# A change to a kernel

A Trainium2 kernel in raw Bass. Each change is traced through the code before it is run; then its result is given, and at the end why.

## The inputs

The reference program's inputs, by name, type and shape:

~~~text
L0_attn_hidden_states: float32 [4, 512, 512]
L0_attn_q_weight: float32 [512, 512]
L0_attn_q_scale: float32 [512]
L0_attn_k_weight: float32 [128, 512]
L0_attn_k_scale: float32 [128]
L0_attn_v_weight: float32 [128, 512]
L0_attn_v_scale: float32 [128]
L0_attn_o_weight: float32 [512, 512]
L0_attn_o_scale: float32 [512]
L0_ffn_w1: float32 [1792, 512]
L0_ffn_mean_w1: float32 [1792, 512]
L0_ffn_w2: float32 [512, 1792]
L0_ffn_mean_w2: float32 [512, 1792]
L0_ffn_w3: float32 [1792, 512]
L0_ffn_mean_w3: float32 [1792, 512]
~~~

## The kernel

This version passes the check below. Parts that the changes do not touch are left out, as marked.

~~~python
import numpy as np
import concourse.bass as bass
from concourse import mybir
from contextlib import ExitStack
FP32 = mybir.dt.float32
FP32R = mybir.dt.float32r
BF16 = mybir.dt.bfloat16
I32 = mybir.dt.int32
ALU = mybir.AluOpType
ACT = mybir.ActivationFunctionType
AX = mybir.AxisListType
P = 128
BATCH, SEQ, HID = 4, 512, 512
HEADS, KV_HEADS = 32, 8
HEAD_DIM = HID // HEADS
REP = HEADS // KV_HEADS
GROUPS = BATCH * KV_HEADS
INTER = 1792
KT = HID // P
TT = SEQ // P
NT = BATCH * TT
IT = INTER // P
QT, KTILE, VTILE, OT = 0, 4, 5, 6
WTILES = 10
# ... lines 25 to 27 left out
GUARD = 1e6
# ... lines 29 to 31 left out
def positive(eng, sem, value):
    if not isinstance(value, int) or value > 0:
        eng.wait_ge(sem, value)
def settle(eng):
    eng.nop(nofuse=True)
class Chain:
    def __init__(self, eng, sem):
        self.eng, self.sem, self.base, self.k, self.saved = eng, sem, 0, 0, 0
    def link(self, ins):
        ins.then_inc(self.sem, 1)
        self.k += 1
        self.eng.wait_ge(self.sem, self.base + self.k)
    def enter(self, i, per):
        self.saved, self.per = self.base + self.k, per
        self.base, self.k = self.saved + i * per, 0
    def leave(self, times):
        assert self.k == self.per, (self.k, self.per)
        self.base, self.k = self.saved + times * self.per, 0
def decoder_layer(nc, x, q_w, q_s, k_w, k_s, v_w, v_s, o_w, o_s, w1, m1, w2, m2, w3, m3, out):
    ctx = ExitStack()
    def sem(name):
        return ctx.enter_context(nc.semaphore(name))
    def sems(name, n):
        return [sem(f"{name}{i}") for i in range(n)]
    def region(scope):
        return lambda name, shape, dt=FP32: scope.enter_context(nc.sbuf_tensor(name, shape, dt))
    q_dram = nc.dram_tensor("q_parts", [GROUPS, 2, HEAD_DIM, REP, SEQ], FP32, kind="Internal").ap()
    k_dram = nc.dram_tensor("k_stack", [GROUPS, 4 * HEAD_DIM, SEQ], FP32, kind="Internal").ap()
    fac_dram = nc.dram_tensor("factors", [2, WTILES, P], FP32, kind="Internal").ap()
    att_dram = nc.dram_tensor("attended", [GROUPS // 4, TT, P, 4 * 64], FP32, kind="Internal").ap()
    x1_dram = nc.dram_tensor("residual", [NT, P, HID], FP32, kind="Internal").ap()
    keep = region(ctx)
    ident = keep("ident", [P, P])
# ... lines 65 to 79 stand in the diff
        scl = sb("scl", [P, WTILES])
        wstat = sb("wstat", [P, 6, WTILES])
        stats = sb("stats", [P, NT, 6])
# ... lines 83 to 89 stand in the diff
        q_hi = sb("q_hi", [P, 5, SEQ], FP32R)
# ... lines 91 to 98 stand in the diff
        k_slot = [sb(f"k_slot{s}", [STACK, SEQ], FP32R) for s in range(4)]
        v_slot = [sb(f"v_slot{s}", [P, TT, 32]) for s in range(2)]
        probs = [sb(f"probs{s}", [P, REP, SEQ]) for s in range(2)]
        nmx = [sb(f"nmx{s}", [P, REP * TT]) for s in range(2)]
        shift = [sb(f"shift{s}", [REP * TT, 2, P], FP32R) for s in range(2)]
# ... lines 104 to 129 stand in the diff
        mn = [sb(f"mn{p}", [P, 3, HID]) for p in range(2)]
        sg = [sb(f"sg{p}", [P, 3, HID]) for p in range(2)]
        dsum = sb("dsum", [P, 3, IT])
        dtot = sb("dtot", [P, 3])
# ... lines 134 to 149 stand in the diff
    w_in = sems("w_in", 3)
    scl_in = sem("scl_in")
# ... lines 152 to 157 left out
    fac_in = sem("fac_in")
# ... lines 159 to 161 left out
    xn_ok = sems("xn_ok", 2)
    xT_ok = sems("xT_ok", 2)
    xh_ok = sems("xh_ok", 2)
    xl_ok = sems("xl_ok", 2)
# ... lines 166 to 169 left out
    ql_ok = sem("ql_ok")
    part_out = sems("part_out", 5)
# ... lines 172 to 179 stand in the diff
    vs_ok = sem("vs_ok")
    s_mm = sem("s_mm")
# ... lines 182 to 185 left out
    shift_in = sems("shift_in", 4)
# ... lines 187 to 190 left out
    uT_ok = sem("uT_ok")
    rec_ok = sem("rec_ok")
# ... lines 193 to 198 stand in the diff
    o_mm = sem("o_mm")
# ... lines 200 to 236 stand in the diff
    @block.sync
    def _(sp):
        for b in range(BATCH):
            sp.dma_start(x_sb[:, b * TT:(b + 1) * TT, :],
                         x[b].rearrange("(t p) c -> p t c", p=P)).then_inc(x_in[b], 16)
        sp.wait_ge(wstat_ok, 3)
# ... lines 243 to 251 stand in the diff
                for m in range(5):
                    for part, (src, ready) in enumerate(((q_hi, qh_ok), (q_lo, ql_ok))):
                        sp.wait_ge(ready, 5 * b + m + 1)
                        if m < 4:
                            for half_tile in range(2):
                                g = 8 * b + 2 * m + half_tile
                                dst = q_dram[bass.ds(g, 1), part].rearrange("o d j t -> (o j) d t")
                                rows = src[64 * half_tile:64 * half_tile + 64, m, :].bitcast(FP32)
                                sp.dma_start(dst, rows).then_inc(part_out[m], 16)
                        else:
                            for copy in range(2):
                                r = (2 * part + copy) * HEAD_DIM
                                dst = k_dram[bass.ds(8 * b, 8), r:r + HEAD_DIM, :]
                                sp.dma_start(dst, src[:, m, :].bitcast(FP32)).then_inc(part_out[m], 16)
        for m in range(5):
            sp.wait_ge(part_out[m], BATCH * 64)
        sp.wait_ge(v_ok, BATCH)
        sp.wait_ge(slot_init, 14)
        def load_group(g, s):
# ... lines 271 to 274 left out
            sp.dma_start(k_slot[s][0:SHIFT_ROW].bitcast(FP32),
                         k_dram[bass.ds(g, 1)].rearrange("o r t -> (o r) t")).then_inc(slot_in[s], 16)
        def load_shift(g, s):
            for part, ready in enumerate((sh_hi, sh_lo)):
                sp.wait_ge(ready, g + 1)
                sp.dma_start(q_slot[s][SHIFT_ROW + part:SHIFT_ROW + part + 1].bitcast(FP32).rearrange("o j (t c) -> o (j t) c", c=P),
                             shift[s % 2][:, part, :].bitcast(FP32)).then_inc(shift_in[s], 16)
        def store_att(i, s):
            sp.wait_ge(att_ok, 4 * i + s + 1)
# ... lines 284 to 288 left out
        def sp_steps(i, first=False, last=False):
            for s in range(4):
                g = 4 * i + s
                if not (last and s > 0):
                    positive(sp, t_mm, 16 * g)
# ... lines 294 to 296 left out
                if not (first and s == 0):
                    store_att(*((i, s - 1) if s else (i - 1, 3)))
        sp_steps(0, first=True)
        with sp.Fori(1, GROUPS // 4 - 1) as i:
            sp_steps(i)
        sp_steps(GROUPS // 4 - 1, last=True)
# ... lines 303 to 317 stand in the diff
                    e = 2 * i + p
                    sp.wait_ge(tile_done[p], 3 * (lap * (IT // 2) + i))
                    for k, (w, m) in enumerate(((w1, m1), (w3, m3))):
                        sp.dma_start(wn[p][:, k, :], w[bass.ds(e * P, P), :]).then_inc(wn_in[p], 16)
                        sp.dma_start(mn[p][:, k, :], m[bass.ds(e * P, P), :]).then_inc(wn_in[p], 16)
                    for w, dst in ((w2, wn), (m2, mn)):
# ... lines 324 to 338 stand in the diff
        pool.wait_ge(const_ok, 1)
        nc.gpsimd.affine_select(out=ident[:], in_=ident[:], compare_op=ALU.not_equal, fill=1.0, base=0,
                                pattern=[[-1, P]], channel_multiplier=1).then_inc(const_ok, 1)
        pool.wait_ge(const_ok, 2)
        nc.gpsimd.tensor_copy(ident16[:], ident[:]).then_inc(const_ok, 1)
# ... lines 344 to 346 left out
        pool.wait_ge(stat_ch, 2 * NT + 1)
# ... lines 348 to 356 left out
        pool.wait_ge(v_ok, BATCH)
        for m in range(5):
            pool.wait_ge(part_out[m], BATCH * 64)
# ... lines 360 to 364 left out
        def fill_values(g, s):
            settle(pool)
            nc.gpsimd.tensor_copy(v_slot[s][:, :, 0:HEAD_DIM],
                                  v_sb[:, bass.ds(g, 1), :, :].rearrange("p o t d -> p (o t) d")).then_inc(vs_ok, 1)
# ... lines 369 to 371 left out
        def pool_steps(base, first=False, last=False):
# ... lines 373 to 383 left out
                        fill_values(g + 1, (s + 1) % 2)
        pool_steps(0, first=True)
# ... lines 386 to 412 stand in the diff
        for src, t0, tiles in ((q_s, QT, 4), (k_s, KTILE, 1), (v_s, VTILE, 1), (o_s, OT, 4)):
            act.dma_start(scl[:, t0:t0 + tiles], src.rearrange("(t p) -> p t", p=P),
                          allow_slow_non_contiguous=True).then_inc(scl_in, 16)
        act.wait_ge(wstat_ok, 1)
        for m in range(WTILES):
# ... lines 418 to 420 left out
        with act.Fori(0, 2) as i:
            for p in range(2):
                b = 2 * i + p
                for kt in range(KT):
# ... lines 425 to 427 left out
                    nc.scalar.activation(xh[p][:, kt, :], BANK[kt], ACT.Copy).then_inc(xh_ok[p], 1)
# ... lines 429 to 436 left out
        act.wait_ge(v_ok, BATCH)
        def act_steps(base, first=False, last=False):
# ... lines 439 to 449 left out
        def copy_u(g):
            act.wait_ge(pv_mm, 4 * g + 4)
            positive(act, uT_ok, g)
            nc.scalar.activation(u_sb[:], BANK[6], ACT.Copy).then_inc(u_ok, 1)
        act_steps(0, first=True)
        with act.Fori(1, GROUPS // 4 - 1) as i:
            act_steps(4 * i)
        act_steps(GROUPS - 4, last=True)
# ... lines 458 to 472 stand in the diff
                act.wait_ge(wT_mm[p], 3 * i)
                nc.scalar.activation(sg[p][:], wn[p][:], ACT.Sign).then_inc(sg_ok[p], 1)
            for p in range(2):
                for k, dst in enumerate((w1T, w3T, w2T)):
# ... lines 477 to 502 stand in the diff
            dve.wait_ge(w_in[n], (16, 32, 16)[n])
            chain.link(v.tensor_reduce(wstat[:, 0, t0:t0 + tiles], w_nat[:, t0:t0 + tiles, :], AX.X, ALU.add,
                                       apply_absolute_value=True))
        chain.link(v.tensor_scalar(wstat[:, 1, :], wstat[:, 0, :], 1.0 / HID, 1e-8, ALU.mult, ALU.max))
        v.reciprocal(wstat[:, 2, :], wstat[:, 1, :]).then_inc(wstat_ok, 1)
        dve.wait_ge(scl_in, 64)
        chain.link(v.tensor_tensor(wstat[:, 5, :], wstat[:, 1, :], scl[:], ALU.mult))
        v.tensor_scalar(wstat[:, 3, :], wstat[:, 5, :], -FLT_MAX, FLT_MAX, ALU.max, ALU.min).then_inc(wstat_ok, 1)
        chain.link(v.tensor_scalar(wstat[:, 0, :], wstat[:, 5, :], 0.0, 0.0, ALU.mult, ALU.is_equal))
        v.tensor_scalar(wstat[:, 4, :], wstat[:, 0, :], -1.0, 1.0, ALU.mult, ALU.add).then_inc(wstat_ok, 1)
        for t in range(NT):
            dve.wait_ge(x_in[t // TT], 16)
            v.bn_stats(stats[:, t, :], x_sb[:, t, :]).then_inc(stat_ch, 1)
        for t in range(NT):
            dve.wait_ge(stat_ch, NT)
            v.bn_aggr(mv[:, t, :], stats[:, t, :]).then_inc(stat_ch, 1)
        dve.wait_ge(stat_ch, 2 * NT)
        v.tensor_scalar(ve[:], mv[:, :, 1], EPS, None, ALU.add).then_inc(stat_ch, 1)
        for m in range(WTILES):
            dve.wait_ge(sgnT_ok, m + 1)
            dst = signs[:, :, m * P:(m + 1) * P] if m < OT else signs_o[:, :, (m - OT) * P:(m - OT + 1) * P]
# ... lines 524 to 530 stand in the diff
                dve.wait_ge(xT_ok[p], 4 * i)
                v.tensor_scalar(xn[p][:, t, :], x_sb[:, bass.ds(tile, 1), :].rearrange("p o c -> p (o c)"),
# ... lines 533 to 539 stand in the diff
                for kt in range(KT):
                    dve.wait_ge(xh_ok[p], 4 * i + kt + 1)
                    v.tensor_tensor(xl[p][:, kt, :], BANK[kt], xh[p][:, kt, :].bitcast(FP32),
                                    ALU.subtract).then_inc(xl_ok[p], 1)
            for p in range(2):
                b = 2 * i + p
                for m in range(5):
# ... lines 547 to 551 left out
                    v.tensor_scalar(g_alt[:], y, GUARD, -GUARD, ALU.min, ALU.max)
                    chain.link(v.tensor_scalar(g_mask[:], y, wstat[:, 4, m:m + 1], 0.0, ALU.mult, ALU.is_equal))
                    settle(dve)
# ... lines 555 to 572 stand in the diff
                last.then_inc(v_ok, 1)
            chain.leave(2)
        for m in range(5):
            dve.wait_ge(part_out[m], BATCH * 64)
# ... lines 577 to 589 left out
        def split_shift(g, s, reused):
# ... lines 591 to 593 left out
            src = BANK[7][0:REP * TT, 0:P]
            v.tensor_scalar(shift[s % 2][:, 0, :], src, -SHIFT_MAX, SHIFT_MAX, ALU.max, ALU.min).then_inc(sh_hi, 1)
            dve.wait_ge(sh_hi, g + 1)
            v.scalar_tensor_tensor(shift[s % 2][:, 1, :], src, -SHIFT_MAX, shift[s % 2][:, 0, :].bitcast(FP32),
                                   ALU.max, ALU.subtract).then_inc(sh_lo, 1)
        def normalise(g, s, reused):
# ... lines 600 to 605 left out
            v.tensor_tensor(att[s % 2][:].rearrange("p t (j d) -> p (t j) d", d=HEAD_DIM), u[:, :, 0:HEAD_DIM],
                            u_rec[:].unsqueeze(2).to_broadcast([P, REP * TT, HEAD_DIM]), ALU.mult
                            ).then_inc(att_ok, 1)
        def dve_steps(i, first=False, last=False):
# ... lines 610 to 628 left out
        dve_steps(0, first=True)
        with dve.Fori(1, GROUPS // 4 - 1) as i:
            dve_steps(i)
        dve_steps(GROUPS // 4 - 1, last=True)
# ... lines 633 to 673 stand in the diff
                v.tensor_reduce(dsum[:, :, bass.ds(2 * i + p, 1)], wn[p][:], AX.X, ALU.add,
                                apply_absolute_value=True).then_inc(tile_done[p], 3)
        for p in range(2):
            dve.wait_ge(tile_done[p], 3 * (IT // 2))
        v.tensor_reduce(dtot[:], dsum[:], AX.X, ALU.add).then_inc(dtot_ok, 1)
        dve.wait_ge(ctot_mm, 1)
        v.tensor_scalar(coeff[:], BANK[7][:, 0:3], 1.0 / (INTER * HID), None, ALU.mult).then_inc(coeff_ok, 1)
        dve.wait_ge(coeff_ok, 1)
        with dve.Fori(0, IT // 2) as i:
            for p in range(2):
                dve.wait_ge(sg_ok[p], i + 1)
# ... lines 685 to 718 stand in the diff
            pe.wait_ge(sgn_ok, m + 1)
            positive(pe, signs_ok, m - 3)
            for kt in range(KT):
                last = tr(BANK[m % 4].bitcast(BF16)[:, kt * P:(kt + 1) * P], w_sgn[:, m, kt * P:(kt + 1) * P], ident16[:])
            last.then_inc(sgnT_ok, 1)
        pe.wait_ge(signs_ok, WTILES)
        with pe.Fori(0, 2) as i:
# ... lines 726 to 732 left out
            for p in range(2):
# ... lines 734 to 742 left out
                pe.wait_ge(vy_ok, b)
# ... lines 744 to 750 left out
        pe.wait_ge(v_ok, BATCH)
# ... lines 752 to 763 left out
        def transpose_maxima(g, s, before):
            pe.wait_ge(s_max, 8 * g + 8)
            positive(pe, att_ok, before)
            tr(BANK[7][0:REP * TT, 0:P], nmx[s % 2][:], ident[:]).then_inc(mT_ok, 1)
# ... lines 768 to 789 left out
        def pe_steps(i, first=False, last=False):
            for s in range(4):
                g = 4 * i + s
                for kt in range(TT):
# ... lines 794 to 804 left out
                    if kt == 2 and last and s == 3:
                        pe.wait_ge(att_ok, g - 1)
# ... lines 807 to 812 left out
        pe_steps(0, first=True)
        with pe.Fori(1, GROUPS // 4 - 1) as i:
            pe_steps(i)
        pe_steps(GROUPS // 4 - 1, last=True)
# ... lines 817 to 846 stand in the diff
                for k in range(3):
                    pe.wait_ge(tile_done[p], 3 * (IT // 2) + 3 * i + k + 1)
                    for t in range(TT):
                        last = tr(BANK[3 * p + k][:, t * P:(t + 1) * P], sg[p][:, k, t * P:(t + 1) * P], ident[:])
                    last.then_inc(wT_mm[p], 1)
        for p in range(2):
            pe.wait_ge(wT_ok[p], 3 * (IT // 2))
        pe.wait_ge(coeff_ok, 1)
        def three(o, lhs_hi, lhs_lo, rhs_hi, rhs_lo, first, final):
# ... lines 856 to 890 stand in the diff
        "L0_ffn_w1", "L0_ffn_mean_w1", "L0_ffn_w2", "L0_ffn_mean_w2", "L0_ffn_w3", "L0_ffn_mean_w3"]
_OUTS = [((BATCH, SEQ, HID), "float32")]
# ... lines 893 to 909 left out
~~~

## The check

Each version is built for the chip and then run in the instruction-level simulator with its race detector on. The run must end, and the outputs must be finite and agree with the reference within bounds. A version can fail by a data race, a semaphore race, a deadlock, NaN or inf, wrong values, a read of memory that it has not written, or a refusal by the build. The simulator fills memory that was never written with NaN and refuses most reads of bytes that still belong to an earlier tile. The race detector takes semaphore waits and drains, with what follows from them, as order. Queue order serves between TensorE's matmuls and transposes, except in the row-tile case below; on another engine it does not order a compute instruction's write after an earlier compute instruction's read, whatever the distance. It also counts as data races, when nothing orders them, two engines on one PSUM bank and 32-partition quadrant, reads included; two matmuls from different row tiles of one tiling mode into one bank and quadrant; and two Pool instructions in which different Q7 cores both read or both write the same 16 partitions, the cores being counted from each operand's start partition. A wait on an engine's compute instruction covers its earlier compute instructions. Most reads of SBUF or PSUM bytes last written under another tensor's name are refused, padding included.

## Change 1, to the kernel above

~~~diff
--- before.py
+++ after.py
@@ -65,15 +65,14 @@
     ident16 = keep("ident16", [P, P], BF16)
     half = keep("minus_half", [P, NT])
     ones = keep("ones", [P, P])
-    x2T = keep("x2T", [P, NT, SEQ])
+    signs_o = keep("signs_o", [P, KT, HID], FP32R)
+    fac_row = keep("fac_row", [P, 2, WTILES - VTILE, P])
     until_c = ExitStack()
     mid = region(until_c)
-    signs_o = mid("signs_o", [P, KT, HID], FP32R)
-    fac_row = mid("fac_row", [P, 2, WTILES, P])
-    x_sb = mid("x_sb", [P, NT, HID])
     v_sb = mid("v_sb", [P, GROUPS, TT, HEAD_DIM])
     with ExitStack() as scope:
         sb = region(scope)
+        x_sb = sb("x_sb", [P, NT, HID])
         w_nat = sb("w_nat", [P, WTILES, HID])
         w_sgn = sb("w_sgn", [P, WTILES, HID], BF16)
         signs = sb("signs_qkv", [P, KT, BIT_IN], FP32R)
@@ -83,7 +82,7 @@
         mv = sb("mv", [P, NT, 2])
         ve = sb("ve", [P, NT])
         rstd = sb("rstd", [P, NT])
-        xn = [x2T[:, TT * p:TT * p + TT, :] for p in range(2)]
+        xn = [sb(f"xn{p}", [P, TT, HID]) for p in range(2)]
         xh = [sb(f"xh{p}", [P, KT, SEQ], FP32R) for p in range(2)]
         xl = [sb(f"xl{p}", [P, KT, SEQ], FP32R) for p in range(2)]
         yq = [w_nat[:, 5 * p:5 * p + 5, :] for p in range(2)]
@@ -91,8 +90,7 @@
         q_lo = sb("q_lo", [P, 5, SEQ], FP32R)
         g_mask = sb("g_mask", [P, SEQ], I32)
         g_alt = sb("g_alt", [P, SEQ])
-        vy = x2T[:, 2 * TT, :].rearrange("p (t c) -> p t c", c=P)
-        vz = sb("vz", [P, TT, P])
+        vy = sb("vy", [P, TT, P])
     with ExitStack() as scope:
         sb = region(scope)
         q_slot = [sb(f"q_slot{s}", [STACK, REP, SEQ], FP32R) for s in range(4)]
@@ -104,26 +102,24 @@
         u_sb = sb("u_sb", [P, SEQ])
         u_rec = sb("u_rec", [P, REP * TT])
         att = [sb(f"att{s}", [P, TT, 64]) for s in range(2)]
-    with ExitStack() as scope:
-        sb = region(scope)
-        an = [sb(f"an{p}", [P, TT, HID]) for p in range(1)]
-        ah = [sb(f"ah{p}", [P, KT, SEQ], FP32R) for p in range(1)]
-        al = [sb(f"al{p}", [P, KT, SEQ], FP32R) for p in range(1)]
-        oy = [sb(f"oy{p}", [P, SEQ]) for p in range(1)]
-        o_mask = sb("o_mask", [P, SEQ], I32)
-        o_alt = sb("o_alt", [P, SEQ])
-        oz = sb("oz", [P, SEQ])
-        x1 = sb("x1", [P, TT, HID])
-        st2 = sb("st2", [P, TT, 6])
-        mv2 = sb("mv2", [P, TT, 2])
-        ve2 = sb("ve2", [P, TT])
-        rstd2 = sb("rstd2", [P, TT])
-        xn2 = sb("xn2", [P, TT, HID])
     until_c.close()
     late = region(ctx)
     w1T = late("w1T", [P, IT, HID])
     w3T = late("w3T", [P, IT, HID])
     w2T = late("w2T", [P, IT, HID])
+    fxh = late("fxh", [P, KT, SEQ], FP32R)
+    fxl = late("fxl", [P, KT, SEQ], FP32R)
+    an = late("an", [P, TT, HID])
+    ah = late("ah", [P, KT, SEQ], FP32R)
+    al = late("al", [P, KT, SEQ], FP32R)
+    x1 = late("x1", [P, TT, HID])
+    oy = late("oy", [P, SEQ])
+    o_mask = late("o_mask", [P, SEQ], I32)
+    o_alt = late("o_alt", [P, SEQ])
+    st2 = late("st2", [P, TT, 6])
+    mv2 = late("mv2", [P, TT, 2])
+    ve2 = late("ve2", [P, TT])
+    rstd2 = late("rstd2", [P, TT])
     with ExitStack() as scope:
         sb = region(scope)
         wn = [sb(f"wn{p}", [P, 3, HID]) for p in range(2)]
@@ -134,16 +130,14 @@
         coeff = sb("coeff", [P, 3])
     with ExitStack() as scope:
         sb = region(scope)
-        wh = [sb(f"wh{p}", [P, 3, HID], FP32R) for p in range(2)]
-        wl = [sb(f"wl{p}", [P, 3, HID], FP32R) for p in range(2)]
-        fxh = sb("fxh", [P, KT, SEQ], FP32R)
-        fxl = sb("fxl", [P, KT, SEQ], FP32R)
-        gate = [sb(f"gate{p}", [P, SEQ]) for p in range(2)]
-        hid = [sb(f"hid{p}", [P, SEQ]) for p in range(2)]
+        wh = [sb(f"wh{p}", [P, 2, HID], FP32R) for p in range(2)]
+        wl = [sb(f"wl{p}", [P, 2, HID], FP32R) for p in range(2)]
+        dh = [sb(f"dh{p}", [P, HID], FP32R) for p in range(2)]
+        dl = [sb(f"dl{p}", [P, HID], FP32R) for p in range(2)]
+        gate = sb("gate", [P, SEQ])
         hh = [sb(f"hh{p}", [P, SEQ], FP32R) for p in range(2)]
         hl = [sb(f"hl{p}", [P, SEQ], FP32R) for p in range(2)]
-        x1r = sb("x1r", [P, TT, HID])
-        ob = [sb(f"ob{p}", [P, HID]) for p in range(2)]
+        res = [sb(f"res{p}", [P, HID]) for p in range(2)]
     psum = ctx.enter_context(nc.psum_tensor("psum", [P, 8, 512], FP32))
     BANK = [psum[:, i, :] for i in range(8)]
     x_in = sems("x_in", BATCH)
@@ -172,8 +166,6 @@
     v_mm = sems("v_mm", 2)
     vy_ok = sem("vy_ok")
     v_ok = sem("v_ok")
-    def w_source(m):
-        return {0: q_w, 1: q_w, 2: q_w, 3: q_w, 4: k_w, 5: v_w}.get(m, o_w)
     slot_in = sems("slot_in", 4)
     cleared = sem("cleared")
     slot_init = sem("slot_init")
@@ -193,6 +185,7 @@
     att_ok = sem("att_ok")
     att_out = sems("att_out", 2)
     an_in = sem("an_in")
+    x_again = sem("x_again")
     aT_ok = sem("aT_ok")
     ah_ok = sem("ah_ok")
     al_ok = sem("al_ok")
@@ -200,37 +193,41 @@
     oy_ok = sem("oy_ok")
     x1_ok = sem("x1_ok")
     x1_out = sem("x1_out")
+    c_ch = sem("c_ch")
     ve2_ok = sem("ve2_ok")
     rstd2_ok = sem("rstd2_ok")
     xn2_ok = sem("xn2_ok")
     x2T_mm = sem("x2T_mm")
-    x2T_ok = sem("x2T_ok")
-    c_ch = sem("c_ch")
+    fxh_ok = sem("fxh_ok")
+    fxl_ok = sem("fxl_ok")
     wn_in = sems("wn_in", 2)
     d_ok = sems("d_ok", 2)
+    tile_done = sems("tile_done", 2)
     dtot_ok = sem("dtot_ok")
     ctot_mm = sem("ctot_mm")
     coeff_ok = sem("coeff_ok")
     sg_ok = sems("sg_ok", 2)
-    tile_done = sems("tile_done", 2)
     wT_mm = sems("wT_mm", 2)
     wT_ok = sems("wT_ok", 2)
-    fxh_ok = sem("fxh_ok")
-    fxl_ok = sem("fxl_ok")
-    wh_a = sems("wh_a", 2)
-    wh_p = sems("wh_p", 2)
-    wl_ok = sems("wl_ok", 2)
-    g_mm = sems("g_mm", 2)
-    u_mm = sems("u_mm", 2)
-    silu_ok = sems("silu_ok", 2)
-    h_ok = sems("h_ok", 2)
-    hh_ok = sems("hh_ok", 2)
-    hl_ok = sems("hl_ok", 2)
-    d_mm = sems("d_mm", 2)
-    x1r_in = sem("x1r_in")
-    ob_ok = sem("ob_ok")
+    wh_ok = sem("wh_ok")
+    wl_ok = sem("wl_ok")
+    dh_ok = sem("dh_ok")
+    dl_ok = sem("dl_ok")
+    g_mm = sem("g_mm")
+    u_mm = sem("u_mm")
+    silu_ok = sem("silu_ok")
+    h_ok = sem("h_ok")
+    hh_ok = sem("hh_ok")
+    hl_ok = sem("hl_ok")
+    d_mm = sem("d_mm")
+    res_in = sems("res_in", 2)
+    res_ok = sem("res_ok")
     out_done = sems("out_done", 2)
     LAST_G = GROUPS - 1
+    GATE, UP, DOWN = 0, 1, 2
+    NORM_BANK = (6, 7, GATE, UP)
+    NORM_STEP = KT + TT
+    CREDIT = 2
     S_AHEAD = 14
     S_USES = GROUPS * 8
     block = ctx.enter_context(nc.Block())
@@ -243,9 +240,10 @@
         sp.dma_start(fac_dram.rearrange("a w p -> p a w"), wstat[:, 3:5, :],
                      allow_slow_non_contiguous=True).then_inc(fac_out, 16)
         sp.wait_ge(fac_out, 16)
-        sp.dma_start(fac_row[:].rearrange("p a w c -> p (a w c)"),
-                     fac_dram.rearrange("a w p -> (a w p)").unsqueeze(0).to_broadcast([P, 2 * WTILES * P])
-                     ).then_inc(fac_in, 16)
+        for a in range(2):
+            sp.dma_start(fac_row[:, a].rearrange("p w c -> p (w c)"),
+                         fac_dram[a, VTILE:].rearrange("w p -> (w p)").unsqueeze(0).to_broadcast([P, (WTILES - VTILE) * P])
+                         ).then_inc(fac_in, 16)
         with sp.Fori(0, 2) as i:
             for p in range(2):
                 b = 2 * i + p
@@ -303,15 +301,18 @@
         store_att(GROUPS // 4 - 1, 3)
         for s in range(2):
             sp.wait_ge(att_out[s], 16 * GROUPS // 2)
-        with sp.Fori(0, BATCH) as b:
-            sp.wait_ge(aT_ok, 4 * b)
+        def load_batch(b):
+            settle(sp)
             for part in range(2):
-                sp.dma_start(an[0][:, :, 256 * part:256 * part + 256],
+                sp.dma_start(an[:, :, 256 * part:256 * part + 256],
                              att_dram[bass.ds(2 * b + part, 1)].rearrange("o t p c -> (o p) t c")).then_inc(an_in, 16)
+            sp.dma_start(x1[:], x[bass.ds(b, 1)].rearrange("o (t p) c -> (o p) t c", p=P)).then_inc(x_again, 16)
+        def store_residual(b):
             sp.wait_ge(x1_ok, 4 * (b + 1))
+            settle(sp)
             sp.dma_start(x1_dram[bass.ds(4 * b, 4)].rearrange("t p c -> p t c"), x1[:]).then_inc(x1_out, 16)
-        sp.wait_ge(x2T_ok, NT)
-        sp.wait_ge(x1_out, 16 * BATCH)
+        load_batch(0)
+        store_residual(0)
         with sp.Fori(0, 2) as lap:
             with sp.Fori(0, IT // 2) as i:
                 for p in range(2):
@@ -324,15 +325,40 @@
                         sp.dma_start(dst[p][:, 2, :].rearrange("p (t c) -> p t c", c=P),
                                      w[:, bass.ds(e * P, P)].rearrange("(t p) c -> p t c", p=P)
                                      ).then_inc(wn_in[p], 16)
-        with sp.Fori(0, BATCH) as b:
-            sp.wait_ge(ob_ok, 4 * b)
-            sp.dma_start(x1r[:], x1_dram[bass.ds(4 * b, 4)].rearrange("t p c -> p t c")).then_inc(x1r_in, 16)
+        def finish_batch(b):
+            def load_res(t):
+                settle(sp)
+                sp.dma_start(res[t % 2][:], x1_dram[bass.ds(4 * b + t, 1)].rearrange("o p c -> (o p) c")
+                             ).then_inc(res_in[t % 2], 16)
+            sp.wait_ge(x1_out, 16 * (b + 1))
+            settle(sp)
+            load_res(0)
+            load_res(1)
             for t in range(TT):
-                sp.wait_ge(ob_ok, 4 * b + t + 1)
+                sp.wait_ge(res_ok, CREDIT + 4 * b + t + 1)
+                settle(sp)
                 sp.dma_start(out[bass.ds(b, 1), t * P:(t + 1) * P, :].rearrange("o p c -> (o p) c"),
-                             ob[t % 2][:]).then_inc(out_done[t % 2], 16)
+                             res[t % 2][:]).then_inc(out_done[t % 2], 16)
+                if t < 2:
+                    sp.wait_ge(out_done[t % 2], 32 * b + 16)
+                    load_res(t + 2)
         for p in range(2):
-            sp.wait_ge(out_done[p], 16 * NT // 2)
+            sp.wait_ge(wT_mm[p], 3 * (IT // 2))
+        with sp.Fori(0, BATCH - 1) as b:
+            sp.wait_ge(x2T_mm, 4 * (b + 1))
+            settle(sp)
+            sp.wait_ge(x1_out, 16 * (b + 1))
+            settle(sp)
+            sp.wait_ge(xn2_ok, 4 * (b + 1))
+            load_batch(b + 1)
+            store_residual(b + 1)
+            finish_batch(b)
+            for p in range(2):
+                sp.wait_ge(out_done[p], 32 * (b + 1))
+                settle(sp)
+        finish_batch(BATCH - 1)
+        for p in range(2):
+            sp.wait_ge(out_done[p], 32 * BATCH)
     @block.gpsimd
     def _(pool):
         nc.gpsimd.memset(ident[:], 0.0).then_inc(const_ok, 1)
@@ -386,27 +412,36 @@
         with pool.Fori(1, GROUPS // 4 - 1) as i:
             pool_steps(4 * i)
         pool_steps(GROUPS - 4, last=True)
-        with pool.Fori(0, BATCH) as b:
+        def norm_factor(b):
             pool.wait_ge(ve2_ok, b + 1)
             nc.gpsimd.tensor_tensor(rstd2[:], ve2[:], half[:, 0:TT], ALU.pow).then_inc(rstd2_ok, 1)
+        norm_factor(0)
         with pool.Fori(0, 2) as lap:
             with pool.Fori(0, IT // 2) as i:
                 for p in range(2):
                     use = lap * (IT // 2) + i
                     pool.wait_ge(wn_in[p], 96 * (use + 1))
                     nc.gpsimd.tensor_tensor(wn[p][:], wn[p][:], mn[p][:], ALU.subtract).then_inc(d_ok[p], 1)
-        with pool.Fori(0, BATCH) as b:
-            with pool.Fori(0, IT // 2) as i:
-                for p in range(2):
-                    use = (IT // 2) * b + i
-                    pool.wait_ge(d_mm[p], use)
-                    pool.wait_ge(wT_ok[0], 3 * (IT // 2))
-                    pool.wait_ge(wT_ok[1], 3 * (IT // 2))
-                    settle(pool)
-                    nc.gpsimd.tensor_copy(wh[p][:, 2, :], w2T[:, bass.ds(2 * i + p, 1), :].rearrange("p o c -> p (o c)")
-                                          ).then_inc(wh_p[p], 1)
+        def split_down(b, e, src, parity):
+            n = IT * b + e
+            pool.wait_ge(d_mm, CREDIT + n - 1)
+            settle(pool)
+            nc.gpsimd.tensor_copy(dh[parity][:], w2T[:, bass.ds(src, 1), :].rearrange("p o c -> p (o c)")
+                                  ).then_inc(dh_ok, 1)
+        for p in range(2):
+            pool.wait_ge(wT_ok[p], 3 * (IT // 2))
+        with pool.Fori(0, BATCH - 1) as b:
+            for e in range(NORM_STEP + 1):
+                split_down(b, e, e, e % 2)
+            norm_factor(b + 1)
+            for e in range(NORM_STEP + 1, IT):
+                split_down(b, e, e, e % 2)
+        with pool.Fori(0, IT // 2) as i:
+            for p in range(2):
+                split_down(BATCH - 1, 2 * i + p, 2 * i + p, p)
     @block.scalar
     def _(act):
+        act.nop(nofuse=True).then_inc(silu_ok, CREDIT)
         for n, (src, t0, tiles) in enumerate(((q_w, QT, 4), (k_w, KTILE, 1), (v_w, VTILE, 1), (o_w, OT, 4))):
             act.dma_start(w_nat[:, t0:t0 + tiles, :], src.rearrange("(t p) c -> p t c", p=P)
                           ).then_inc(w_in[(0, 1, 1, 2)[n]], 16)
@@ -458,15 +493,18 @@
         copy_u(LAST_G)
         act.wait_ge(att_out[0], 16 * GROUPS // 2)
         act.wait_ge(att_out[1], 16 * GROUPS // 2)
-        with act.Fori(0, BATCH) as b:
-            for kt in range(KT):
-                act.wait_ge(aT_ok, 4 * b + kt + 1)
-                act.wait_ge(o_mm, 4 * b)
-                nc.scalar.activation(ah[0][:, kt, :], BANK[kt], ACT.Copy).then_inc(ah_ok, 1)
-            for kt in range(KT):
-                act.wait_ge(x2T_mm, 4 * b + kt + 1)
-                nc.scalar.activation(x2T[:, bass.ds(4 * b + kt, 1), :].rearrange("p o c -> p (o c)"), BANK[kt],
-                                     ACT.Copy).then_inc(x2T_ok, 1)
+        def hi_attended(b, kt):
+            act.wait_ge(aT_ok, 4 * b + kt + 1)
+            positive(act, o_mm, 4 * b)
+            nc.scalar.activation(ah[:, kt, :], BANK[6 + kt % 2], ACT.Copy).then_inc(ah_ok, 1)
+        def hi_norm(b, kt):
+            act.wait_ge(x2T_mm, 4 * b + kt + 1)
+            positive(act, u_mm, IT * b)
+            nc.scalar.activation(fxh[:, kt, :], BANK[NORM_BANK[kt]], ACT.Copy).then_inc(fxh_ok, 1)
+        for kt in range(KT):
+            hi_attended(0, kt)
+        for kt in range(KT):
+            hi_norm(0, kt)
         with act.Fori(0, IT // 2) as i:
             for p in range(2):
                 act.wait_ge(d_ok[p], IT // 2 + i + 1)
@@ -477,26 +515,43 @@
                     act.wait_ge(wT_mm[p], 3 * i + k + 1)
                     nc.scalar.activation(dst[:, bass.ds(2 * i + p, 1), :].rearrange("p o c -> p (o c)"),
                                          BANK[3 * p + k], ACT.Copy).then_inc(wT_ok[p], 1)
-        with act.Fori(0, BATCH) as b:
+        def hi_gate_up(n, src, parity):
+            if n is not None:
+                act.wait_ge(u_mm, n - 1)
+            for k, w in enumerate((w1T, w3T)):
+                nc.scalar.activation(wh[parity][:, k, :], w[:, bass.ds(src, 1), :].rearrange("p o c -> p (o c)"),
+                                     ACT.Copy).then_inc(wh_ok, 1)
+        def act_tile(b, e, nxt, p):
+            n = IT * b + e
+            act.wait_ge(g_mm, n + 1)
+            act.wait_ge(hl_ok, CREDIT + n)
+            nc.scalar.activation(gate[:], BANK[GATE], ACT.Silu).then_inc(silu_ok, 1)
+            act.wait_ge(h_ok, CREDIT + n + 1)
+            act.wait_ge(d_mm, CREDIT + n - 1)
+            nc.scalar.activation(hh[p][:], gate[:], ACT.Copy).then_inc(hh_ok, 1)
+            if nxt is not None:
+                hi_gate_up(n + 2, nxt, p)
+        for p in range(2):
+            act.wait_ge(wT_ok[p], 3 * (IT // 2))
+        for p in range(2):
+            hi_gate_up(None, p, p)
+        with act.Fori(0, BATCH - 1) as b:
+            for e in range(IT):
+                act_tile(b, e, (e + 2) % IT, e % 2)
+                if e < KT:
+                    hi_attended(b + 1, e)
             for kt in range(KT):
-                act.wait_ge(u_mm[0], (IT // 2) * b)
-                act.wait_ge(u_mm[1], (IT // 2) * b)
-                nc.scalar.activation(fxh[:, kt, :], x2T[:, bass.ds(4 * b + kt, 1), :].rearrange("p o c -> p (o c)"),
-                                     ACT.Copy).then_inc(fxh_ok, 1)
-            with act.Fori(0, IT // 2) as i:
-                for p in range(2):
-                    use = (IT // 2) * b + i
-                    act.wait_ge(d_mm[p], use)
-                    for k, src in enumerate((w1T, w3T)):
-                        nc.scalar.activation(wh[p][:, k, :], src[:, bass.ds(2 * i + p, 1), :].rearrange("p o c -> p (o c)"),
-                                             ACT.Copy).then_inc(wh_a[p], 1)
-                    act.wait_ge(g_mm[p], use + 1)
-                    act.wait_ge(h_ok[p], use)
-                    nc.scalar.activation(gate[p][:], BANK[p], ACT.Silu).then_inc(silu_ok[p], 1)
-                    act.wait_ge(h_ok[p], use + 1)
-                    nc.scalar.activation(hh[p][:], hid[p][:], ACT.Copy).then_inc(hh_ok[p], 1)
+                hi_norm(b + 1, kt)
+        with act.Fori(0, IT // 2 - 1) as i:
+            for p in range(2):
+                act_tile(BATCH - 1, 2 * i + p, 2 * i + p + 2, p)
+        for e in range(IT - 2, IT):
+            act_tile(BATCH - 1, e, None, e % 2)
     @block.vector
     def _(dve):
+        dve.nop(nofuse=True).then_inc(h_ok, CREDIT)
+        dve.nop(nofuse=True).then_inc(hl_ok, CREDIT)
+        dve.nop(nofuse=True).then_inc(res_ok, CREDIT)
         v = nc.vector
         chain = Chain(dve, dve_ch)
         for n, (t0, tiles) in enumerate(((QT, 4), (KTILE, 2), (OT, 4))):
@@ -524,7 +579,7 @@
             src = BANK[m % 4].bitcast(BF16)[:, 0:HID].rearrange("p (t c) -> p t c", c=P)
             v.tensor_copy(dst, src).then_inc(signs_ok, 1)
         dve.wait_ge(rstd_ok, 1)
-        dve.wait_ge(fac_in, 16)
+        dve.wait_ge(fac_in, 32)
         def norm(i, p):
             for t in range(TT):
                 tile = 4 * (2 * i + p) + t
@@ -533,7 +588,7 @@
                                 mv[:, bass.ds(tile, 1), 0:1].rearrange("p o c -> p (o c)"),
                                 rstd[:, bass.ds(tile, 1)], ALU.subtract, ALU.mult).then_inc(xn_ok[p], 1)
         with dve.Fori(0, 2) as i:
-            chain.enter(i, 2 * (5 + 3))
+            chain.enter(i, 2 * (5 + 2))
             for p in range(2):
                 norm(i, p)
             for p in range(2):
@@ -555,18 +610,17 @@
                     v.copy_predicated(g_alt[:], g_mask[:], y).then_inc(yg_ok, 1)
                     dve.wait_ge(qh_ok, 5 * b + m + 1)
                     v.tensor_tensor(q_lo[:, m, :], g_alt[:], q_hi[:, m, :].bitcast(FP32), ALU.subtract).then_inc(ql_ok, 1)
-                row = [fac_row[:, a, VTILE, :].unsqueeze(1).to_broadcast([P, TT, P]) for a in range(2)]
+                row = [fac_row[:, a, 0, :].unsqueeze(1).to_broadcast([P, TT, P]) for a in range(2)]
                 alt = g_alt[:].rearrange("p (t c) -> p t c", c=P)
                 mask = g_mask[:].rearrange("p (t c) -> p t c", c=P)
                 dve.wait_ge(v_mm[p], i + 1)
-                v.tensor_tensor(vy, BANK[7].rearrange("p (t c) -> p t c", c=P), row[0], ALU.mult).then_inc(vy_ok, 1)
+                v.tensor_tensor(vy[:], BANK[7].rearrange("p (t c) -> p t c", c=P), row[0], ALU.mult).then_inc(vy_ok, 1)
                 dve.wait_ge(vy_ok, b + 1)
                 dve.wait_ge(ql_ok, 5 * (b + 1))
-                v.tensor_scalar(alt, vy, GUARD, -GUARD, ALU.min, ALU.max)
-                chain.link(v.tensor_tensor(vz[:], vy, row[1], ALU.mult))
-                chain.link(v.tensor_scalar(mask, vz[:], 0.0, None, ALU.is_equal))
+                v.tensor_scalar(alt, vy[:], GUARD, -GUARD, ALU.min, ALU.max)
+                chain.link(v.scalar_tensor_tensor(mask, vy[:], 0.0, row[1], ALU.mult, ALU.is_equal))
                 settle(dve)
-                chain.link(v.copy_predicated(alt, mask, vy))
+                chain.link(v.copy_predicated(alt, mask, vy[:]))
                 for kv in range(KV_HEADS):
                     last = v.tensor_copy(v_sb[:, bass.ds(8 * b + kv, 1), :, :].rearrange("p o t d -> p (o t) d"),
                                          alt[:, :, kv * HEAD_DIM:(kv + 1) * HEAD_DIM])
@@ -633,41 +687,50 @@
         normalise(LAST_G, 3, 16 * (GROUPS // 2 - 1))
         for p in range(2):
             dve.wait_ge(att_out[p], 16 * GROUPS // 2)
-        with dve.Fori(0, BATCH) as b:
-            chain.enter(b, TT * 7 + 1)
-            for kt in range(KT):
-                dve.wait_ge(ah_ok, 4 * b + kt + 1)
-                v.tensor_tensor(al[0][:, kt, :], BANK[kt], ah[0][:, kt, :].bitcast(FP32), ALU.subtract
-                                ).then_inc(al_ok, 1)
-            row = [fac_row[:, a, OT:OT + 4, :].rearrange("p t c -> p (t c)") for a in range(2)]
-            for t in range(TT):
-                y = oy[0][:]
-                dve.wait_ge(o_mm, 4 * b + t + 1)
-                v.tensor_tensor(y, BANK[4 + t % 2], row[0], ALU.mult).then_inc(oy_ok, 1)
-                dve.wait_ge(oy_ok, 4 * b + t + 1)
-                chain.link(v.tensor_tensor(o_alt[:], y, y, ALU.is_equal))
-                chain.link(v.scalar_tensor_tensor(o_alt[:], o_alt[:], GUARD, y, ALU.mult, ALU.min))
-                chain.link(v.tensor_scalar(o_alt[:], o_alt[:], -GUARD, None, ALU.max))
-                chain.link(v.tensor_tensor(oz[:], y, row[1], ALU.mult))
-                chain.link(v.tensor_scalar(o_mask[:], oz[:], 0.0, None, ALU.is_equal))
-                settle(dve)
-                chain.link(v.copy_predicated(o_alt[:], o_mask[:], y))
-                dve.wait_ge(x1_out, 16 * b)
-                v.tensor_tensor(x1[:, t, :], x_sb[:, bass.ds(4 * b + t, 1), :].rearrange("p o c -> p (o c)"),
-                                o_alt[:], ALU.add).then_inc(x1_ok, 1)
-                dve.wait_ge(x1_ok, 4 * b + t + 1)
-                chain.link(v.bn_stats(st2[:, t, :], x1[:, t, :]))
+        def lo_attended(b, kt):
+            dve.wait_ge(ah_ok, 4 * b + kt + 1)
+            v.tensor_tensor(al[:, kt, :], BANK[6 + kt % 2], ah[:, kt, :].bitcast(FP32), ALU.subtract).then_inc(al_ok, 1)
+        def lo_norm(b, kt):
+            dve.wait_ge(fxh_ok, 4 * b + kt + 1)
+            v.tensor_tensor(fxl[:, kt, :], BANK[NORM_BANK[kt]], fxh[:, kt, :].bitcast(FP32), ALU.subtract
+                            ).then_inc(fxl_ok, 1)
+        def residual(b, t, chain):
+            row = [fac_row[:, a, OT - VTILE:OT - VTILE + KT, :].rearrange("p t c -> p (t c)") for a in range(2)]
+            y = oy[:]
+            dve.wait_ge(o_mm, 4 * b + t + 1)
+            v.tensor_tensor(y, BANK[6 + t % 2], row[0], ALU.mult).then_inc(oy_ok, 1)
+            dve.wait_ge(oy_ok, 4 * b + t + 1)
+            chain.link(v.tensor_tensor(o_alt[:], y, y, ALU.is_equal))
+            chain.link(v.scalar_tensor_tensor(o_alt[:], o_alt[:], GUARD, y, ALU.mult, ALU.min))
+            v.tensor_scalar(o_alt[:], o_alt[:], -GUARD, None, ALU.max)
+            chain.link(v.scalar_tensor_tensor(o_mask[:], y, 0.0, row[1], ALU.mult, ALU.is_equal))
+            settle(dve)
+            chain.link(v.copy_predicated(o_alt[:], o_mask[:], y))
+            if t == 0:
+                dve.wait_ge(x_again, 16 * (b + 1))
+            v.tensor_tensor(x1[:, t, :], x1[:, t, :], o_alt[:], ALU.add).then_inc(x1_ok, 1)
+            dve.wait_ge(x1_ok, 4 * b + t + 1)
+            chain.link(v.bn_stats(st2[:, t, :], x1[:, t, :]))
+        def second_norm(b, chain):
             settle(dve)
             for t in range(TT):
                 last = v.bn_aggr(mv2[:, t, :], st2[:, t, :])
             chain.link(last)
             v.tensor_scalar(ve2[:], mv2[:, :, 1], EPS, None, ALU.add).then_inc(ve2_ok, 1)
             dve.wait_ge(rstd2_ok, b + 1)
-            dve.wait_ge(x2T_mm, 4 * b)
+            dve.wait_ge(aT_ok, 4 * (b + 1))
             for t in range(TT):
-                v.tensor_scalar(xn2[:, t, :], x1[:, t, :], mv2[:, t, 0:1], rstd2[:, t:t + 1],
+                v.tensor_scalar(an[:, t, :], x1[:, t, :], mv2[:, t, 0:1], rstd2[:, t:t + 1],
                                 ALU.subtract, ALU.mult).then_inc(xn2_ok, 1)
-            chain.leave(BATCH)
+        per_batch = TT * 5 + 1
+        c_chain = Chain(dve, c_ch)
+        for kt in range(KT):
+            lo_attended(0, kt)
+        for t in range(TT):
+            residual(0, t, c_chain)
+        second_norm(0, c_chain)
+        for kt in range(KT):
+            lo_norm(0, kt)
         with dve.Fori(0, IT // 2) as i:
             for p in range(2):
                 dve.wait_ge(d_ok[p], i + 1)
@@ -685,34 +748,53 @@
                 for k in range(3):
                     v.scalar_tensor_tensor(sg[p][:, k, :], sg[p][:, k, :], coeff[:, k:k + 1], mn[p][:, k, :],
                                            ALU.mult, ALU.add).then_inc(tile_done[p], 1)
-        with dve.Fori(0, BATCH) as b:
+        def lo_gate_up(done, src, parity):
+            for k, w in enumerate((w1T, w3T)):
+                dve.wait_ge(wh_ok, done + k + 1)
+                v.tensor_tensor(wl[parity][:, k, :], w[:, bass.ds(src, 1), :].rearrange("p o c -> p (o c)"),
+                                wh[parity][:, k, :].bitcast(FP32), ALU.subtract).then_inc(wl_ok, 1)
+        def dve_tile(b, e, src, nxt, p):
+            n = IT * b + e
+            dve.wait_ge(silu_ok, CREDIT + n + 1)
+            dve.wait_ge(u_mm, n + 1)
+            v.tensor_tensor(gate[:], gate[:], BANK[UP], ALU.mult).then_inc(h_ok, 1)
+            dve.wait_ge(hh_ok, n + 1)
+            v.tensor_tensor(hl[p][:], gate[:], hh[p][:].bitcast(FP32), ALU.subtract).then_inc(hl_ok, 1)
+            dve.wait_ge(dh_ok, n + 1)
+            v.tensor_tensor(dl[p][:], w2T[:, bass.ds(src, 1), :].rearrange("p o c -> p (o c)"),
+                            dh[p][:].bitcast(FP32), ALU.subtract).then_inc(dl_ok, 1)
+            if nxt is not None:
+                lo_gate_up(2 * (n + 2), nxt, p)
+        def results(b):
+            dve.wait_ge(d_mm, CREDIT + IT * (b + 1))
+            for t in range(TT):
+                dve.wait_ge(res_in[t % 2], 32 * b + 16 * (t // 2 + 1))
+                v.tensor_tensor(res[t % 2][:], BANK[DOWN + t], res[t % 2][:], ALU.add).then_inc(res_ok, 1)
+        for p in range(2):
+            lo_gate_up(2 * p, p, p)
+        with dve.Fori(0, BATCH - 1) as b:
+            c_chain.enter(b, per_batch)
+            for e in range(IT):
+                dve_tile(b, e, e, (e + 2) % IT, e % 2)
+                if e < KT:
+                    lo_attended(b + 1, e)
+                elif e < KT + TT:
+                    residual(b + 1, e - KT, c_chain)
+                elif e == NORM_STEP:
+                    second_norm(b + 1, c_chain)
             for kt in range(KT):
-                dve.wait_ge(fxh_ok, 4 * b + kt + 1)
-                v.tensor_tensor(fxl[:, kt, :], x2T[:, bass.ds(4 * b + kt, 1), :].rearrange("p o c -> p (o c)"),
-                                fxh[:, kt, :].bitcast(FP32), ALU.subtract).then_inc(fxl_ok, 1)
-            with dve.Fori(0, IT // 2) as i:
-                for p in range(2):
-                    use = (IT // 2) * b + i
-                    for k, src in enumerate((w1T, w3T, w2T)):
-                        if k < 2:
-                            dve.wait_ge(wh_a[p], 2 * use + k + 1)
-                        else:
-                            dve.wait_ge(wh_p[p], use + 1)
-                        v.tensor_tensor(wl[p][:, k, :], src[:, bass.ds(2 * i + p, 1), :].rearrange("p o c -> p (o c)"),
-                                        wh[p][:, k, :].bitcast(FP32), ALU.subtract).then_inc(wl_ok[p], 1)
-                    dve.wait_ge(silu_ok[p], use + 1)
-                    dve.wait_ge(u_mm[p], use + 1)
-                    dve.wait_ge(hh_ok[p], use)
-                    v.tensor_tensor(hid[p][:], gate[p][:], BANK[2 + p], ALU.mult).then_inc(h_ok[p], 1)
-                    dve.wait_ge(hh_ok[p], use + 1)
-                    v.tensor_tensor(hl[p][:], hid[p][:], hh[p][:].bitcast(FP32), ALU.subtract).then_inc(hl_ok[p], 1)
-            for t in range(TT):
-                dve.wait_ge(d_mm[1], (IT // 2) * (b + 1))
-                dve.wait_ge(x1r_in, 16 * (b + 1))
-                dve.wait_ge(out_done[t % 2], 16 * (2 * b + t // 2))
-                v.tensor_tensor(ob[t % 2][:], BANK[4 + t], x1r[:, t, :], ALU.add).then_inc(ob_ok, 1)
+                lo_norm(b + 1, kt)
+            results(b)
+            c_chain.leave(BATCH - 1)
+        with dve.Fori(0, IT // 2 - 1) as i:
+            for p in range(2):
+                dve_tile(BATCH - 1, 2 * i + p, 2 * i + p, 2 * i + p + 2, p)
+        for e in range(IT - 2, IT):
+            dve_tile(BATCH - 1, e, e, None, e % 2)
+        results(BATCH - 1)
     @block.tensor
     def _(pe):
+        pe.nop(nofuse=True).then_inc(d_mm, CREDIT)
         mm, tr = nc.tensor.matmul, nc.tensor.transpose
         pe.wait_ge(const_ok, 5)
         for m in range(WTILES):
@@ -817,30 +899,45 @@
         weigh_values(LAST_G, 3, TT - 1)
         pe.wait_ge(att_ok, LAST_G)
         transpose_values(LAST_G, GROUPS)
-        with pe.Fori(0, BATCH) as b:
-            pe.wait_ge(an_in, 32 * (b + 1))
-            pe.wait_ge(x2T_ok, 4 * b)
-            pe.wait_ge(att_ok, GROUPS)
+        def transpose_attended(b, kt):
+            if kt == 0:
+                pe.wait_ge(an_in, 32 * (b + 1))
+                positive(pe, fxl_ok, 4 * b)
+            if kt >= 2:
+                pe.wait_ge(al_ok, 4 * b + kt - 1)
+            for t in range(TT):
+                last = tr(BANK[6 + kt % 2][:, t * P:(t + 1) * P], an[:, t, kt * P:(kt + 1) * P], ident[:])
+            last.then_inc(aT_ok, 1)
+        def project(b, t):
+            if t == 0:
+                pe.wait_ge(al_ok, 4 * (b + 1))
+            if t >= 2:
+                pe.wait_ge(oy_ok, 4 * b + t - 1)
             for kt in range(KT):
-                for t in range(TT):
-                    last = tr(BANK[kt][:, t * P:(t + 1) * P], an[0][:, t, kt * P:(kt + 1) * P], ident[:])
-                last.then_inc(aT_ok, 1)
-            pe.wait_ge(al_ok, 4 * (b + 1))
+                mm(BANK[6 + t % 2], ah[:, kt, t * P:(t + 1) * P], signs_o[:, kt, :], start=(kt == 0), stop=False)
+                last = mm(BANK[6 + t % 2], al[:, kt, t * P:(t + 1) * P], signs_o[:, kt, :],
+                          start=False, stop=(kt == KT - 1))
+            last.then_inc(o_mm, 1)
+        def transpose_norm(b, kt):
+            if kt == 0:
+                pe.wait_ge(xn2_ok, 4 * (b + 1))
+                pe.wait_ge(oy_ok, 4 * (b + 1))
+            if kt >= 2:
+                if not isinstance(b, int):
+                    pe.wait_ge((silu_ok, h_ok)[kt - 2], CREDIT + IT * b)
             for t in range(TT):
-                pe.wait_ge(oy_ok, 4 * b + max(t - 1, 0))
-                for kt in range(KT):
-                    mm(BANK[4 + t % 2], ah[0][:, kt, t * P:(t + 1) * P], signs_o[:, kt, :], start=(kt == 0), stop=False)
-                    last = mm(BANK[4 + t % 2], al[0][:, kt, t * P:(t + 1) * P], signs_o[:, kt, :],
-                              start=False, stop=(kt == KT - 1))
-                last.then_inc(o_mm, 1)
-            pe.wait_ge(xn2_ok, 4 * (b + 1))
-            for kt in range(KT):
-                for t in range(TT):
-                    last = tr(BANK[kt][:, t * P:(t + 1) * P], xn2[:, t, kt * P:(kt + 1) * P], ident[:])
-                last.then_inc(x2T_mm, 1)
+                last = tr(BANK[NORM_BANK[kt]][:, t * P:(t + 1) * P], an[:, t, kt * P:(kt + 1) * P], ident[:])
+            last.then_inc(x2T_mm, 1)
+        pe.wait_ge(att_ok, GROUPS)
+        for kt in range(KT):
+            transpose_attended(0, kt)
+        for t in range(TT):
+            project(0, t)
+        for kt in range(KT):
+            transpose_norm(0, kt)
         pe.wait_ge(dtot_ok, 1)
         mm(BANK[7][:, 0:3], ones[:], dtot[:], start=True, stop=True).then_inc(ctot_mm, 1)
-        pe.wait_ge(x2T_ok, NT)
+        pe.wait_ge(fxl_ok, KT)
         with pe.Fori(0, IT // 2) as i:
             for p in range(2):
                 pe.wait_ge(wT_ok[p], 3 * i)
@@ -856,35 +953,51 @@
             mm(o, lhs_hi, rhs_hi, start=first, stop=False)
             mm(o, lhs_hi, rhs_lo, start=False, stop=False)
             return mm(o, lhs_lo, rhs_hi, start=False, stop=final)
-        def gate_up(p, use):
-            for k, (b0, ok, done) in enumerate(((0, silu_ok, g_mm), (2, h_ok, u_mm))):
-                pe.wait_ge(wl_ok[p], 3 * use + k + 1)
-                pe.wait_ge(ok[p], use)
+        def gate_up(n, p, start=None):
+            for k, (bank, used, done) in enumerate(((GATE, silu_ok, g_mm), (UP, h_ok, u_mm))):
+                pe.wait_ge(wl_ok, 2 * n + k + 1)
+                pe.wait_ge(used, CREDIT + n)
                 for kt in range(KT):
                     c = slice(kt * P, (kt + 1) * P)
-                    last = three(BANK[b0 + p], wh[p][:, k, c], wl[p][:, k, c], fxh[:, kt, :], fxl[:, kt, :],
+                    last = three(BANK[bank], wh[p][:, k, c], wl[p][:, k, c], fxh[:, kt, :], fxl[:, kt, :],
                                  kt == 0, kt == KT - 1)
-                last.then_inc(done[p], 1)
-        def down(p, use, first, final):
-            pe.wait_ge(wl_ok[p], 3 * use + 3)
-            pe.wait_ge(hl_ok[p], use + 1)
+                last.then_inc(done, 1)
+        def down(n, p, first, final):
+            pe.wait_ge(dl_ok, n + 1)
+            pe.wait_ge(hl_ok, CREDIT + n + 1)
             for t in range(TT):
                 c = slice(t * P, (t + 1) * P)
-                last = three(BANK[4 + t], hh[p][:, c], hl[p][:, c], wh[p][:, 2, :], wl[p][:, 2, :], first, final)
-            last.then_inc(d_mm[p], 1)
-        with pe.Fori(0, BATCH) as b:
+                last = three(BANK[DOWN + t], hh[p][:, c], hl[p][:, c], dh[p][:], dl[p][:], first, final)
+            last.then_inc(d_mm, 1)
+        with pe.Fori(0, BATCH - 1) as b:
             pe.wait_ge(fxl_ok, 4 * (b + 1))
-            gate_up(0, (IT // 2) * b)
-            gate_up(1, (IT // 2) * b)
-            pe.wait_ge(ob_ok, 4 * b)
-            down(0, (IT // 2) * b, True, False)
-            with pe.Fori(1, IT // 2) as i:
-                use = (IT // 2) * b + i
-                gate_up(0, use)
-                down(1, use - 1, False, False)
-                gate_up(1, use)
-                down(0, use, False, False)
-            down(1, (IT // 2) * (b + 1) - 1, False, True)
+            for e in range(IT):
+                gate_up(IT * b + e, e % 2)
+                if e == 1:
+                    pe.wait_ge(res_ok, CREDIT + 4 * b)
+                if e > 0:
+                    down(IT * b + e - 1, (e - 1) % 2, e == 1, False)
+                if e < KT:
+                    transpose_attended(b + 1, e)
+                elif e < KT + TT:
+                    project(b + 1, e - KT)
+                elif e == IT - 2:
+                    for kt in range(2):
+                        transpose_norm(b + 1, kt)
+            for kt in range(2, KT):
+                transpose_norm(b + 1, kt)
+            down(IT * (b + 1) - 1, 1, False, True)
+        n = IT * (BATCH - 1)
+        pe.wait_ge(fxl_ok, 4 * BATCH)
+        gate_up(n, 0)
+        gate_up(n + 1, 1)
+        pe.wait_ge(res_ok, CREDIT + 4 * (BATCH - 1))
+        down(n, 0, True, False)
+        with pe.Fori(1, IT // 2) as i:
+            for p in range(2):
+                gate_up(n + 2 * i + p, p)
+                down(n + 2 * i + p - 1, 1 - p, False, False)
+        down(IT * BATCH - 1, 1, False, True)
     ctx.close()
 _INS = ["L0_attn_hidden_states", "L0_attn_q_weight", "L0_attn_q_scale", "L0_attn_k_weight", "L0_attn_k_scale",
         "L0_attn_v_weight", "L0_attn_v_scale", "L0_attn_o_weight", "L0_attn_o_scale",
~~~

### Trace

1. Hunks in order.
 - Memory: `x2T` and `vz` go. `signs_o` and a five-tile `fac_row` become permanent. `x_sb`, `xn`, `vy` are scoped. `an`, `ah`, `al`, `x1`, `oy`, `fxh`, `fxl` and the statistics are `late`. New `dh`, `dl`, single `gate`, `res`.
 - Semaphores: `x_again`, `dh_ok`, `dl_ok`, `res_in`, `res_ok`; several pairs become single. `CREDIT = 2`, `NORM_BANK = (6, 7, 0, 1)`.
 - SP: `fac_row` in two DMAs; `load_batch`, `store_residual`, `finish_batch`.
 - Pool: `norm_factor`, `split_down`.
 - ACT: `hi_attended`, `hi_norm`, `hi_gate_up`, `act_tile`.
 - DVE: fused mask, `residual`, `second_norm`, `dve_tile`, `results`, chain sizes.
 - PE: batch b+1's projection and norm interleaved into batch b's FFN.

2. Space. Permanent: 512+256+64+512+8192+5120 = 14656 bytes. Late: 3×28672 + 6×8192 + 3×2048 + 160 = 141472, giving 156128. The tile scope adds 36864 plus under 300; the FFN scope adds 8192+8192+4096+4096+2048+4096+4096+4096 = 38912, giving 195040. The Trainium skill puts usable space near 208 KiB (212992), so about 17 KiB remains. The first scope is near 175 KB. Space closes.

3. Is `fac_row` indexed right? It holds tiles 5..9. V uses index 0; O uses `OT - VTILE` = 1 to 5. Two DMAs raise `fac_in` to 32 and `dve.wait_ge(fac_in, 32)` takes both. Closed.

4. Fused mask: `(y*0.0) is_equal row1`. `wstat[:,4]` is 0 for a finite factor and 1 otherwise. Finite y with row1 = 0 gives true; NaN or inf gives false; row1 = 1 gives false. The old form differed only at y = 0 with a non-finite factor, where `alt` is already 0. Equivalent.

5. Chain counts. V section: two links plus five in the m loop, 7 per batch, matching `2 * (5 + 2)`. `residual` links is_equal, min, mask, copy_predicated, bn_stats: 5, times 4, plus one in `second_norm` = 21 = `per_batch`. The unlinked `max` on `o_alt` is followed by the linked mask, and a wait on an engine's compute instruction covers its earlier compute instructions, so copy_predicated is ordered. The unlinked V `tensor_scalar(alt, ...)` closes the same way. `enter(b, 21)` starts at 21 after the straight-line batch 0, and `leave(3)` fits three trips.

6. Does the FFN scope overwrite live tile data? `wh`, `wl`, `dh`, `dl` lie over `wn`/`mn`; `gate`, `hh`, `hl` over `sg`; `res` over the end of `sg1` and `dsum`/`dtot`/`coeff`. ACT and Pool wait `wT_ok[p]` 21, which follows `wT_mm`, which follows `tile_done` from the last DVE reads. DVE enters through `wh_ok`. SP waits `wT_mm[p]` 21 before any `res` load. The late buffers are first written after `att_out` reached its end, or after `ve2_ok` for `rstd2`. Closed.

7. Attention side, b = 0. `load_batch(0)` writes `an` and `x1`; PE waits `an_in` 32. kt = 0..3 use banks 6,7,6,7; kt = 2 waits `al_ok` 1, which follows `ah_ok` 1, so both readers of bank 6 are done. `project` t = 0 waits `al_ok` 4; t = 2 waits `oy_ok` 1. `residual` waits `x_again` 16 before the in-place add. `second_norm` waits `aT_ok` 4 before overwriting `an`. `transpose_norm` takes banks 6, 7, 0, 1 after `oy_ok` 4; banks 0 and 1 are free since PE waited `att_ok` GROUPS. `ctot` in bank 7 waits `dtot_ok`, behind every `lo_norm`.

8. Tile handshake at n = 0. PE `gate_up(0)`: `wl_ok` 1 and 2, `silu_ok` 2, `h_ok` 2, all met by the nops plus `lo_gate_up(0, 0, 0)`. ACT: `g_mm` 1, `hl_ok` 2, Silu makes `silu_ok` 3. DVE: `silu_ok` 3, `u_mm` 1, in-place multiply makes `h_ok` 3. ACT: `h_ok` 3, `d_mm` 1, writes `hh`. DVE: `hh_ok` 1, `hl`; `dh_ok` 1, `dl`. ACT then writes `wh[0]` for n = 2 after `u_mm` 1. PE `gate_up(1)`, `res_ok` 2, `down(0)` with `dl_ok` 1 and `hl_ok` 3.

9. Middle trip, n = 6. `hh[0]` is reused from n = 4: `d_mm` ≥ 7 means five real downs, 0..4. `dh[0]` uses the same count in `split_down`; `hl` and `dl` inherit it through `hh_ok` and `dh_ok`. `wh[0]` for n = 8 waits `u_mm` 7, and `wl` follows `wh_ok` 17 and 18. Does Silu overwrite `gate` early? `hl_ok` ≥ 8 means tiles 0..5 are subtracted, and that subtraction followed ACT's own read. Closed.

10. Does the interleave deadlock? At e = 0 PE waits `an_in` 32(b+2). SP needs `x2T_mm`, `x1_out`, `xn2_ok` at batch b and the previous batch's finished output; all precede. At e = 8 DVE waits `rstd2_ok` b+2; Pool has issued splits 0..8 and then `norm_factor(b+1)`, where `ve2_ok` comes from that same DVE step. PE wants `xn2_ok` at e = 12, after it. `project` t waits an `oy_ok` from two tiles back. No cycle.

11. Batch boundary. Bank 0 for norm kt = 2 waits `silu_ok` 2+14(b+1), every Silu; bank 1 waits the matching `h_ok`. The expression b+1 is not an int, so the guard emits both waits. ACT overwrites `fxh` after `u_mm` 14(b+1); DVE overwrites `fxl` after `fxh_ok`. PE starts the next batch on `fxl_ok` 4(b+1). `transpose_attended(b+1, 0)` waits that same count before reusing banks 6 and 7. Down banks 2..5 restart only after `res_ok` 2+4b.

12. SP buffers. `load_batch(b+1)` overwrites `an` after `x2T_mm`, and `x1` after `x1_out` and `xn2_ok`, so the DMA reader and DVE readers are done. In `finish_batch` t = 0: `res_in[0]` 32b+16, add, `res_ok`, store, `out_done[0]` 32b+16, then load t = 2, which brings `res_in[0]` to 32b+32. At most one DMA is in flight on each of these semaphores. `x1_dram` is read after `x1_out` 16(b+1).

13. Could the credit nops make a semaphore race? Each counter (`silu_ok`, `h_ok`, `hl_ok`, `res_ok`, `d_mm`) is raised by one engine alone, the nop first. The Trainium skill warns that a nop's increment does not signal completion of earlier engine work, but these open their streams and claim nothing. The lowest wait, `d_mm` ≥ 1, is met by the nop alone, as meant.

14. Tail. Batch 3's loops cover e = 0..11 with next tiles up to 13; e = 12 and 13 run with `None`. PE ends with `down(55)`; DVE waits `d_mm` 58 = 2+56. `wl_ok` reaches 112, and `gate_up(55)` needs 112. SP ends at `out_done` 128 = 8 stores of 16. Counts agree.

15. Weighing. No fault was found. The riskiest new access is the norm transpose into the GATE and UP banks during the previous batch, closed by `pe.wait_ge((silu_ok, h_ok)[kt - 2], CREDIT + IT * b)`; next is the single `gate`, closed by `act.wait_ge(hl_ok, CREDIT + n)`. The forecast is a pass, with residual doubt over register use in the long dynamic bodies.

Verdict before the run: it passes the check (chance of passing: 84 in 100).

### Result

The version passed the check.

## Why change 1 passed

A near version failed with a data race:

~~~text
RaceCondition: Single-core race (core 0)
READ(res0) without proper synchronization with prior op WRITE(res0) that updates res_in0 to 16, but this READ only waited on res_in0 >= 0. Both are SDMA packets (numbered per (queue, engine) ring, over the whole run, in the order their producers registered them): prior is packets on HWDGE queue of SP (qSPDynamicHW) engines 0,1,2,3,4,5,6,7,8,9,10,11,12,13,14,15 (#455 on engine 0); current is packets on HWDGE queue of SP (qSPDynamicHW) engines 0,1,2,3,4,5,6,7,8,9,10,11,12,13,14,15 (#457 on engine 0): same ring (engine 0), but no packet from #455 up to (not including) #457 carries DMB, and a bit  [cut]
[cut]
~~~

From that version to this one:

~~~diff
--- before.py
+++ after.py
@@ -332,8 +332,9 @@
                              ).then_inc(res_in[t % 2], 16)
             sp.wait_ge(x1_out, 16 * (b + 1))
+            settle(sp)
             load_res(0)
             load_res(1)
             for t in range(TT):
-                sp.wait_ge(res_ok, 4 * b + t + 1)
+                sp.wait_ge(res_ok, CREDIT + 4 * b + t + 1)
                 settle(sp)
                 sp.dma_start(out[bass.ds(b, 1), t * P:(t + 1) * P, :].rearrange("o p c -> (o p) c"),
@@ -346,5 +347,7 @@
         with sp.Fori(0, BATCH - 1) as b:
             sp.wait_ge(x2T_mm, 4 * (b + 1))
+            settle(sp)
             sp.wait_ge(x1_out, 16 * (b + 1))
+            settle(sp)
             sp.wait_ge(xn2_ok, 4 * (b + 1))
             load_batch(b + 1)
@@ -353,4 +356,5 @@
             for p in range(2):
                 sp.wait_ge(out_done[p], 32 * (b + 1))
+                settle(sp)
         finish_batch(BATCH - 1)
         for p in range(2):
~~~

The easiest place to break is the store in `finish_batch`. `dve.nop(nofuse=True).then_inc(res_ok, CREDIT)` starts `res_ok` at 2, so SP must wait for `CREDIT + 4 * b + t + 1`. For b = 0, t = 0 that is 3, which only the first DVE add in `results` supplies. That add follows `d_mm` 58 − 42 = 16 and `res_in[0]` 16, so the load has landed and the sum is written.

The near version waited for `4 * b + t + 1`, that is 1 and 2, both met by the nop. The store to `out` could then read `res0` while `load_res(0)` was still writing it. The message shows this: the prior WRITE(res0) raises `res_in0` to 16, while the READ had waited only for 0. Packets #455 and #457 fit the load and the store, with `load_res(1)` likely between them.

The deciding rule is in the Trainium skill and in the message: one ring does not order a DMA's read after an earlier DMA's write of the same bytes; a wait on the completion semaphore does. On a chip the near version could also store the residual without the FFN sum (not run). The diff also adds four `settle(sp)` calls, one of them before the loads in the same hunk. No run isolates their effect, and the message does not name them.

The trace in hindsight. Step 12 decided it: "`res_in[0]` 32b+16, add, `res_ok`, store" is the chain that orders load, add and store. It left out the number: the wait is 2+4b+t+1, so 3 for the first store, against 2 given by the nop. Step 13 listed `res_ok` among the credited counters but did not check each waiter for the offset, and step 15 ranked other accesses as riskiest. One count in step 11 is off by one batch: `fxl_ok` 4(b+1) is what PE waits for at the start of batch b, and the next batch starts on 4(b+2); the conclusion stands. The result settles the space, and in the simulator the races and deadlock. It also settles the doubt over "register use in the long dynamic bodies". Step 7's claim that banks 0 and 1 are free rests partly on left-out attention lines.

To carry over. When a semaphore is given a starting credit, check that every wait on it on every engine adds that credit, above all a wait before a DMA that reads a buffer just loaded by another DMA on the same queue.
